# A change to a kernel

A Trainium2 kernel in raw Bass. Each change is traced through the code before it is run; then its result is given, and at the end why.

## The inputs

From the reference program:

~~~python
kernel_name = 'mk_lm_tower_d2_tok_ids512_r4_0073d5'
~~~

The reference program's inputs, by name, type and shape:

~~~text
x: int32 [2, 2048]
L0_tok_weight: float32 [8000, 128]
L0_attn_Wq: float32 [128, 128]
L0_attn_bq: float32 [128]
L0_attn_Wk: float32 [128, 128]
L0_attn_bk: float32 [128]
L0_attn_Wv: float32 [128, 128]
L0_attn_bv: float32 [128]
L0_attn_Wo: float32 [128, 128]
L0_attn_bo: float32 [128]
L0_ffn_Ins_tk: float32 [1, 16, 128]
L0_ffn_gate_w: float32 [128, 8]
L0_ffn_expert_w: float32 [8, 128, 128]
L0_ffn_expert_b: float32 [8, 128]
L0_ffn_gamma_w: float32 [8, 128]
L0_ffn_beta_w: float32 [8, 128, 128]
L0_ffn_rmod_w: float32 [128, 8]
L1_attn_qkv_w: float32 [384, 128]
L1_attn_qkv_b: float32 [384]
L1_attn_out_w: float32 [128, 128]
L1_attn_out_b: float32 [128]
L1_ffn_ln_g: float32 [128]
L1_ffn_ln_b: float32 [128]
L1_ffn_w_r: float32 [8, 128]
L1_ffn_b_r: float32 [8]
L1_ffn_W1: float32 [8, 128, 512]
L1_ffn_b1: float32 [8, 512]
L1_ffn_W2: float32 [8, 512, 128]
L1_ffn_b2: float32 [8, 128]
~~~

## The kernel

This version passes the check below. Parts that the changes do not touch are left out, as marked.

~~~python
from contextlib import ExitStack
import concourse.bass as bass
from concourse import mybir
ALU = mybir.AluOpType
ACT = mybir.ActivationFunctionType
AX = mybir.AxisListType
F32 = mybir.dt.float32
BF16 = mybir.dt.bfloat16
I32 = mybir.dt.int32
P = 128
BATCH = 2
SEQ = 2048
D = 128
HEADS = 8
DH = D // HEADS
TILES = BATCH * SEQ // P
BH = BATCH * HEADS
SEQ_TILES = SEQ // P
N = 512
CHUNKS = BATCH * SEQ // N
PER = N // P
E = 8
FF = 512
# ... lines 24 to 27 left out
ROWS = 2 * P
SORTED_TILES = (BEST * TOKENS - E) // ROWS + E
PER_PART = SORTED_TILES * ROWS // P
# ... lines 31 to 33 left out
PARTS = 3
Q_PART = (0, 0, 0, 1, 1, 2)
K_PART = (0, 1, 2, 0, 1, 0)
SLOTS = len(Q_PART)
SROWS = SLOTS * DH
MROW = SROWS
class Kit:
# ... lines 41 to 45 left out
    def lasting_sem(self, name):
        return self.ctx.enter_context(self.nc.semaphore(name))
    def sem(self, name):
        sem = self.nc.alloc_semaphore(name=name)
        self.phase.append(sem)
        return sem
    def end_phase(self):
        for sem in self.cleared:
            self.nc.release_semaphore(sem)
        for sem in self.phase:
            self.nc.gpsimd.sem_clear(sem)
        self.phase, self.cleared = [], self.phase
def gather(pool, k, ids_dram, table, h, ident, rows_in):
    pool.dma_start(k.ids[:, :], ids_dram[:, :]).then_inc(k.ids_in, 16)
    pool.memset(ident[:, :], 0.0).then_inc(k.blank, 1)
    pool.wait_ge(k.blank, 1)
    pool.affine_select(out=ident[:, :], in_=ident[:, :], compare_op=ALU.not_equal, fill=1.0,
                       base=0, pattern=[[-1, P]], channel_multiplier=1).then_inc(k.blank, 1)
    pool.wait_ge(k.ids_in, 16)
    for t in range(TILES):
        pool.indirect_dma_start(h[:, t, :], None, table[:, :],
# ... lines 67 to 79 stand in the diff
        def _(dve):
            if "vector" in at_start:
                at_start["vector"](dve)
            def moments_of(g):
                if rows_in is not None:
                    dve.wait_ge(rows_in[g], 16 * G)
                for t in range(g * G, g * G + G):
                    dve.bn_stats(stats[:, t, :], src[:, t, :]).then_inc(stats_done, 1)
                dve.wait_ge(stats_done, (g + 1) * G)
                for t in range(g * G, g * G + G):
                    dve.bn_aggr(mv[:, t, :], stats[:, t, :]).then_inc(moments, 1)
                dve.wait_ge(moments, (g + 1) * G)
                s = slice(g * G, g * G + G)
                dve.tensor_scalar(std[:, s], mv[:, s, 1], EPS, None, ALU.add).then_inc(var_ready, 1)
            def scales_of(g):
                s = slice(g * G, g * G + G)
                dve.wait_ge(std_ready, g + 1)
                dve.reciprocal(rstd[:, s], std[:, s]).then_inc(rstd_ready, 1)
                dve.wait_ge(rstd_ready, g + 1)
                dve.scalar_tensor_tensor(shift[:, s], mv[:, s, 0], -1.0, rstd[:, s], ALU.mult,
                                         ALU.mult).then_inc(shift_ready, 1)
            for g in range(groups):
                moments_of(g)
                if g:
                    scales_of(g - 1)
            scales_of(groups - 1)
        @block.gpsimd
# ... lines 107 to 150 stand in the diff
        @block.tensor
        def _(pe):
            for c in range(CHUNKS):
                x = xT[:, c * N:(c + 1) * N]
                if c >= 2:
                    pe.wait_ge(rest, 2 * (c - 1))
                for which in range(2):
                    pe.matmul(bank(c, which), w[:, which, :], x, start=True, stop=True).then_inc(made, 1)
                if c >= 2:
                    pe.wait_ge(v_taken, c - 1)
                for j in range(PER):
                    mm = pe.matmul(bank(c, 2)[:, j * P:(j + 1) * P], xT[:, c * N + j * P:c * N + (j + 1) * P],
                                   w[:, 2, :], start=True, stop=True)
                mm.then_inc(made, 1)
        @block.scalar
        def _(act):
# ... lines 167 to 173 stand in the diff
            first(0)
            for m in range(2 * CHUNKS):
                if m + 1 < 2 * CHUNKS:
                    first(m + 1)
                act.wait_ge(rest, m + 1)
                act.activation(part_ring[:, m % R, 1, :], rest_ring[:, m % R, :], ACT.Copy).then_inc(second_cut, 1)
        @block.vector
        def _(dve):
            def third(m):
                dve.wait_ge(second_cut, m + 1)
                dve.tensor_tensor(part_ring[:, m % R, 2, :], rest_ring[:, m % R, :], part_ring[:, m % R, 1, :],
                                  ALU.subtract).then_inc(third_cut, 1)
            for m in range(2 * CHUNKS):
                c, which = m // 2, m % 2
                dve.wait_ge(first_cut, m + 1)
                dve.scalar_tensor_tensor(rest_ring[:, m % R, :], bank(c, which), b[:, which:which + 1],
                                         part_ring[:, m % R, 0, :], ALU.add, ALU.subtract).then_inc(rest, 1)
                if m >= 1:
                    third(m - 1)
                if which == 1:
                    bi, t0 = c * PER // SEQ_TILES, c * PER % SEQ_TILES
                    dve.wait_ge(made, 3 * c + 3)
                    for j in range(PER):
                        vt = dve.tensor_tensor(
                            v_all[:, bi * HEADS:(bi + 1) * HEADS, t0 + j, :],
                            bank(c, 2)[:, j * P:(j + 1) * P].rearrange("p (h d) -> p h d", d=DH),
                            bv_row[:, :].rearrange("p (h d) -> p h d", d=DH), ALU.add)
                    vt.then_inc(v_taken, 1)
            third(2 * CHUNKS - 1)
        @block.sync
        def _(sp):
            for m in range(2 * CHUNKS):
                c, which = m // 2, m % 2
# ... lines 207 to 216 stand in the diff
    ST_LEAD = PV_LEAD + RING
    S_LEAD = ST_LEAD + G + 4
    NST, NS, SETS = 2, 4, 4
    ORDER = (("ST", 0), ("ST", 1), ("S", 0), ("S", 1), ("S", 2), ("S", 3), ("ST", 2), ("ST", 3))
    STEPS = SETS * G
# ... lines 222 to 228 stand in the diff
    st_ready, exp_done, pv_done = k.sem(tag + "st_ready"), k.sem(tag + "exp_done"), k.sem(tag + "pv_done")
    v_ready, o_copied, o_turned = k.sem(tag + "v_ready"), k.sem(tag + "o_copied"), k.sem(tag + "o_turned")
    o_rec, o_free, primed, h_done = k.sem(tag + "o_rec"), k.sem(tag + "o_free"), k.sem(tag + "primed"), k.sem(tag + "h_done")
    mx, negm, mrest, mparts, mturn, rec = k.mx, k.negm, k.mrest, k.mparts, k.mturn, k.rec
    heads = attn[:, :, :].rearrange("p (b t) (h d) -> p b t h d", b=BATCH, h=HEADS)
    class At:
        def __init__(self, i, tau, lead):
            self.s = tau + lead
            self.g = i * STEPS + self.s
            self.n = i * SETS + self.s // G
            self.in_head = self.s % G
    def rounds(eng, body):
        with eng.Fori(0, LOOPS) as i:
            body(i, False)
        body(LOOPS, True)
    def live(at, last, lead):
        return not last or at.s < STEPS
    def st_place(at, u):
        tail = at.g - (TOTAL - S_LEAD + ST_LEAD) if isinstance(at.g, int) else -1
        if tail < 0:
            return st_bank + u % NST, NST
        return st_bank + u, U if tail else (NST, NST, None, None)[u]
# ... lines 251 to 261 stand in the diff
                sp.wait_ge(m_out, (n + 1) * 16)
                rows = m_dram[s % 2].rearrange("(a t) (c r) -> c t a r", a=4, r=32)
# ... lines 264 to 272 stand in the diff
                    if not (last and j == SETS - 1):
# ... lines 274 to 287 stand in the diff
                q, key = at.in_head, u
                pe.matmul(banks[:, bank, :], q_st[0:SROWS, s, q * P:(q + 1) * P],
                          k_st[0:SROWS, s, key * N:(key + 1) * N], start=True, stop=True).then_inc(s_ready, 1)
            def scores_t(at, u):
                s = at.s // G % SETS
                if u == 0 and at.in_head == 0:
                    pe.wait_ge(mrow_in, (at.n + 1) * 16 * 4)
                bank, ago = st_place(at, u)
                if ago is None:
                    pe.wait_ge(s_used, TOTAL * U)
                elif not (isinstance(at.g, int) and at.g * U + u < ago):
                    pe.wait_ge(exp_done, at.g * U + (u - ago + 1))
                pe.matmul(banks[:, bank, :], k_st[0:MROW + PARTS, s, at.in_head * P:(at.in_head + 1) * P],
                          q_st[0:MROW + PARTS, s, u * N:(u + 1) * N], start=True, stop=True).then_inc(st_ready, 1)
            def values(at):
                two = at.s // G % 2
                if at.in_head == 0:
# ... lines 305 to 307 left out
                for u in range(U):
                    mm = pe.matmul(banks[32 * u:32 * u + 32, o_bank + two, :], v_st[:, two, at.in_head, :],
                                   probs[:, at.s % RING, u, :], start=at.in_head == 0, stop=at.in_head == G - 1)
                mm.then_inc(pv_done, 1)
            def turn(at):
                two = at.s // G % 2
                pe.wait_ge(o_copied, at.n + 1)
                for j in range(4):
                    mm = pe.transpose(banks[:, o_bank + two, j * P:(j + 1) * P], o_sb[:, two, j * P:(j + 1) * P], ident[:, :])
                mm.then_inc(o_turned, 1)
# ... lines 318 to 328 left out
            def body(i, last):
                for tau in range(STEPS):
                    fin, pv, st, s = (At(i, tau, lead) for lead in (0, PV_LEAD, ST_LEAD, S_LEAD))
# ... lines 332 to 338 left out
                    if fin.in_head == G - 1:
                        turn(fin)
            rounds(pe, body)
        @block.scalar
        def _(act):
            def exps(at):
                if not (isinstance(at.g, int) and at.g < RING):
                    act.wait_ge(pv_done, at.g - RING + 1)
                for u in range(U):
                    act.wait_ge(st_ready, at.g * U + u + 1)
                    act.activation(probs[:, at.s % RING, u, :], banks[:, st_place(at, u)[0], :], ACT.Exp,
                                   scale=scale).then_inc(exp_done, 1)
            def copy_out(at):
                two = at.s // G % 2
                act.wait_ge(pv_done, (at.n + 1) * G)
                act.activation(o_sb[:, two, :], banks[:, o_bank + two, :], ACT.Copy).then_inc(o_copied, 1)
            for g in range(ST_LEAD):
                exps(At(0, g, 0))
# ... lines 357 to 366 stand in the diff
            def maxima(at):
                two = at.s // G % 2
                for u in range(0, U, 2):
                    dve.wait_ge(s_ready, at.g * U + u + 2)
                    pair = banks[:, s_bank + u:s_bank + u + 2, :].rearrange("p b n -> p (b n)")
                    dve.tensor_reduce(mx[:, two, at.in_head, u // 2:u // 2 + 1], pair, AX.X, ALU.max).then_inc(s_used, 2)
            def head_maximum(at):
                two = at.s // G % 2
                dve.wait_ge(s_used, (at.n + 1) * G * U)
                dve.tensor_reduce(negm[:, two, :], mx[:, two, :, :], AX.X, ALU.max, negate=True).then_inc(mx_ready, 1)
            def turn_maximum(at):
                two = at.s // G % 2
                dve.wait_ge(m_cut, 3 * (at.n + 1))
                if not (isinstance(at.n, int) and at.n < 2):
                    dve.wait_ge(m_out, (at.n - 1) * 16)
                dve.transpose(mturn[:, two, :], mparts[:, two, :, :].rearrange("p c t -> p (c t)")).then_inc(m_turned, 1)
            def divide(at):
                two = at.s // G % 2
                dve.wait_ge(o_turned, at.n + 1)
                view = banks[:, o_bank + two, :].rearrange("p (j c r) -> p c j r", j=4, c=4)
                dve.reciprocal(rec[:, two, :, :], view[:, :, :, DH]).then_inc(o_rec, 1)
                dve.wait_ge(o_rec, at.n + 1)
                for c in range(4):
                    out = heads[:, bass.ds(at.n // HEADS, 1), 4 * c:4 * c + 4, bass.ds(at.n % HEADS, 1), :].rearrange(
# ... lines 391 to 396 left out
            dve.memset(k_st[MROW:MROW + PARTS, :, :], 1.0).then_inc(primed, 1)
# ... lines 398 to 404 left out
            def body(i, last):
                for tau in range(STEPS):
                    fin, s = At(i, tau, 0), At(i, tau, S_LEAD)
# ... lines 408 to 411 left out
                    before = At(i, tau, S_LEAD - 1)
# ... lines 413 to 418 left out
        def _(pool):
            def stage_v(n, two):
                src = v_all[:, bass.ds(n * SEQ_TILES, SEQ_TILES), :] if not isinstance(n, int) else \
                    v_all[:, n * SEQ_TILES:(n + 1) * SEQ_TILES, :]
                pool.wait_ge(h_done, 2)
                pool.tensor_copy(v_st[:, two, :, 0:DH], src).then_inc(v_ready, 1)
            def cut_maximum(n, two):
# ... lines 426 to 430 left out
                part = [mparts[:, two, p, 0:SEQ_TILES] for p in range(PARTS)]
                pool.tensor_tensor(part[0], negm[:, two, :], nothing, ALU.add).then_inc(m_cut, 1)
                pool.wait_ge(m_cut, 3 * n + 1)
                pool.tensor_tensor(mrest[:, two, :], negm[:, two, :], part[0], ALU.subtract).then_inc(m_cut2, 1)
                pool.wait_ge(m_cut2, n + 2)
                pool.tensor_tensor(part[1], mrest[:, two, :], nothing, ALU.add).then_inc(m_cut, 1)
                pool.wait_ge(m_cut, 3 * n + 2)
                pool.tensor_tensor(part[2], mrest[:, two, :], part[1], ALU.subtract).then_inc(m_cut, 1)
            pool.memset(v_st[:, :, :, :], 0.0).then_inc(h_done, 1)
            pool.wait_ge(h_done, 1)
            pool.memset(v_st[:, :, :, DH:DH + 1], 1.0).then_inc(h_done, 1)
            stage_v(0, 0)
            stage_v(1, 1)
            for c in range(CHUNKS):
                x = h[:, c * PER:(c + 1) * PER, :]
                pool.tensor_tensor(x, x, bo_row[:, :].unsqueeze(1).to_broadcast([P, PER, P]), ALU.add).then_inc(h_done, 1)
            cut_maximum(0, 0)
            def body(i, last):
                for j in range(SETS):
# ... lines 450 to 452 left out
                    if not (last and j >= SETS - 2):
                        pool.wait_ge(pv_done, (n + 1) * G)
                        stage_v(n + 2, j % 2)
            rounds(pool, body)
def project_out(nc, k, tag, attn, wo, h, banks, ident, turned_sb):
    turned, copied, made, added = k.sem(tag + "turned"), k.sem(tag + "copied"), k.sem(tag + "made"), k.sem(tag + "added")
    with nc.Block() as block:
        @block.tensor
        def _(pe):
            def turn(c):
                if c >= 2:
                    pe.wait_ge(copied, c - 1)
                for j in range(PER):
                    mm = pe.transpose(banks[:, c % 2, j * P:(j + 1) * P], attn[:, c * PER + j, :], ident[:, :])
                mm.then_inc(turned, 1)
            def mult(c):
                pe.wait_ge(copied, c + 1)
                if c >= 2:
                    pe.wait_ge(added, c - 1)
                for j in range(PER):
                    mm = pe.matmul(banks[:, 2 + c % 2, j * P:(j + 1) * P], turned_sb[:, c % 2, j * P:(j + 1) * P],
                                   wo, start=True, stop=True)
                mm.then_inc(made, 1)
            turn(0)
            for c in range(CHUNKS):
                if c + 1 < CHUNKS:
                    turn(c + 1)
                mult(c)
        @block.scalar
        def _(act):
            for c in range(CHUNKS):
                act.wait_ge(turned, c + 1)
                if c >= 2:
                    act.wait_ge(made, c - 1)
                act.activation(turned_sb[:, c % 2, :], banks[:, c % 2, :], ACT.Copy).then_inc(copied, 1)
        @block.vector
        def _(dve):
            for c in range(CHUNKS):
                dve.wait_ge(made, c + 1)
# ... lines 492 to 512 stand in the diff
                if c >= 2:
                    pe.wait_ge(copied, c - 1)
                for j in range(PER):
                    mm = pe.transpose(banks[0:E, 1 + c % 2, j * P:(j + 1) * P], weights[:, c * PER + j, :], ident[:, :])
                mm.then_inc(turned, 1)
        @block.scalar
        def _(act):
            act.wait_ge(shift_ready, 1)
            act.activation(ex, shifted, ACT.Exp).then_inc(ex_ready, 1)
            for c in range(CHUNKS if weights_t is not None else 0):
                act.wait_ge(turned, c + 1)
                act.activation(weights_t[:, c * N:(c + 1) * N], banks[0:E, 1 + c % 2, :], ACT.Copy).then_inc(copied, 1)
        @block.vector
        def _(dve):
            n = [0]
            def then(ins):
# ... lines 529 to 536 stand in the diff
            dve.tensor_scalar(pick, shifted, 0.0, None, ALU.is_ge).then_inc(shift_ready, 1)
            dve.wait_ge(shift_ready, 1)
            rank = k.rank[:, :].unsqueeze(1).to_broadcast([P, TILES, E])
            then(dve.tensor_tensor(score, pick, rank, ALU.mult))
            then(dve.tensor_reduce(top, score, AX.X, ALU.max))
            then(dve.tensor_tensor(sel1, score, wide(top), ALU.is_equal))
            then(dve.scalar_tensor_tensor(logits, sel1, -BIG, shifted, ALU.mult, ALU.add))
            then(dve.tensor_reduce(top, logits, AX.X, ALU.max))
            then(dve.tensor_tensor(pick, logits, wide(top), ALU.is_equal))
            then(dve.tensor_tensor(score, pick, rank, ALU.mult))
            then(dve.tensor_reduce(top, score, AX.X, ALU.max))
            then(dve.tensor_tensor(pick, score, wide(top), ALU.is_equal))
            then(dve.tensor_tensor(both, sel1, pick, ALU.add))
            dve.wait_ge(ex_ready, 1)
            then(dve.tensor_tensor(score, both, ex, ALU.mult))
            then(dve.tensor_reduce(den, ex if all_experts else score, AX.X, ALU.add))
            then(dve.reciprocal(top, den))
            dve.tensor_tensor(weights[:, :, :], score, wide(top), ALU.mult).then_inc(w_ready, 1)
        if blank_slots is not None:
            slots_dram, rows_sb = blank_slots
            zeroed = k.sem(tag + "zeroed")
            @block.gpsimd
            def _(pool):
                pool.memset(rows_sb[:, :, :], 0.0).then_inc(zeroed, 1)
                pool.wait_ge(zeroed, 1)
                pool.tensor_copy(rows_sb[:, :, D:D + 1], k.pad_dst.unsqueeze(2)).then_inc(zeroed, 1)
            @block.sync
            def _(sp):
                sp.wait_ge(zeroed, 2)
                sp.dma_start(slots_dram.rearrange("(p j) c -> p j c", p=P), rows_sb[:, :, :]).then_inc(k.slots_blank, 16)
def mixture_constants(k, ins, w16, expert_b, beta_w, banks, loaded):
    mean, mean_wide, mean_diag, sixteenth = k.ins_mean, k.mean_wide, k.mean_diag, k.sixteenth
    set_, mean_made, mean_out, wide_ready, made, done = (k.sem("c_" + s) for s in ("set", "mean", "mean_out", "wide", "made", "done"))
    def vector(dve):
# ... lines 571 to 580 left out
        dve.tensor_scalar(mean_wide[:, :], mean_wide[:, :], mean[:, :], None, ALU.mult).then_inc(wide_ready, 1)
        for e in range(E):
            dve.tensor_copy(mean_diag[:, e, e:e + 1], mean[:, :]).then_inc(wide_ready, 1)
        dve.wait_ge(made, 3)
        dve.tensor_copy(k.gamma_router[:, :], banks[:, 5, 0:2 * E]).then_inc(done, 1)
        dve.tensor_copy(k.gamma_col[:, :], banks[0:E, 6, 0:1]).then_inc(done, 1)
        dve.wait_ge(done, 2)
        dve.scalar_tensor_tensor(k.offsets[:, :], expert_b, k.gamma_col[:, :], banks[0:E, 7, 0:D],
                                 ALU.mult, ALU.add).then_inc(done, 1)
    def tensor(pe):
# ... lines 591 to 594 left out
        pe.matmul(banks[:, 5, 0:2 * E], mean_wide[:, :], w16, start=True, stop=True).then_inc(made, 1)
        pe.matmul(banks[0:E, 6, 0:1], w16[:, 0:E], mean[:, :], start=True, stop=True).then_inc(made, 1)
        for e in range(E):
            mm = pe.matmul(banks[0:E, 7, 0:D], mean_diag[:, e, :], beta_w[:, e, :], start=e == 0, stop=e == E - 1)
        mm.then_inc(made, 1)
    return {"vector": vector, "tensor": tensor}
def mix_linear(nc, k, xT, expert_w, comb, comb_t, offsets, h, banks, scaled_sb, half_sum):
    made, offset_made, off_done, taken = k.sem("l_made"), k.sem("l_offset"), k.sem("l_offdone"), k.sem("l_taken")
    cg_ready, scaled, paired, summed, added = (k.sem("l_" + s) for s in ("cg", "scaled", "paired", "summed", "added"))
    cg = k.route[:, 0, :, :]
    EH = E // 2
    SLOT = 3
    with nc.Block() as block:
        @block.tensor
        def _(pe):
            for t in range(TILES):
                if t % PER == 0:
# ... lines 612 to 614 left out
                    for j in range(PER):
                        mm = pe.matmul(banks[:, 6 + c % 2, j * P:(j + 1) * P], comb_t[:, (t + j) * P:(t + j + 1) * P],
                                       offsets, start=True, stop=True)
                    mm.then_inc(offset_made, 1)
                for half in range(2):
                    if t >= SLOT:
                        pe.wait_ge((taken, scaled)[half], (t - SLOT + 1) * EH)
                    pe.matmul(banks[:, 2 * (t % SLOT) + half, :], xT[:, t * P:(t + 1) * P],
                              expert_w[:, half * N:(half + 1) * N], start=True, stop=True).then_inc(made, 1)
        @block.scalar
        def _(act):
            act.wait_ge(cg_ready, 1)
            for t in range(TILES):
# ... lines 628 to 630 left out
                for e in range(EH):
                    act.activation(scaled_sb[:, t % 2, e, :], banks[:, 2 * (t % SLOT) + 1, e * D:(e + 1) * D], ACT.Copy,
                                   scale=cg[:, t, EH + e:EH + e + 1]).then_inc(scaled, 1)
        @block.gpsimd
        def _(pool):
# ... lines 636 to 645 left out
        def _(dve):
# ... lines 647 to 672 left out
        self.i, self.first, self.slot = i, first, first % 4
    def index(self, add=0):
        return self.i * 4 + (self.first + add)
    def use(self, add=0):
# ... lines 677 to 690 left out
def mix_mlp(nc, k, rows_sb, slots_dram, y_dram, experts, b2, gain, bias, gates, gates_t, y, h, out, banks, ident, bufs):
# ... lines 692 to 694 left out
    step, row_sums, counts_made = k.sem("m_step"), k.sem("m_row_sums"), k.sem("m_counts")
    experts_known, slots_known, doubled, sent = (k.sem("m_" + n) for n in ("experts", "slots", "doubled", "sent"))
    turned, gates_out, off_made, off_done = (k.sem("m_" + n) for n in ("g_turned", "g_out", "offset", "off_done"))
    base, gate_ready = k.sem("m_base"), k.sem("m_gate")
# ... lines 699 to 702 left out
    added, stored = k.sem("m_added"), k.sem("m_stored")
# ... lines 704 to 710 left out
    with nc.Block() as block:
        @block.vector
        def _(dve):
            n = [0]
            def then(ins):
                n[0] += 1
                ins.then_inc(step, 1)
                dve.wait_ge(step, n[0])
            row_sum, at, tiles, end = (k.small[:, i, :] for i in range(4))
# ... lines 720 to 765 left out
            def body(tile):
# ... lines 767 to 769 left out
                if ahead.known(SORTED_TILES):
                    if isinstance(tile.i, int):
                        rows = k.tile_expert[:, ahead.first:ahead.first + 1]
                    else:
                        rows = k.tile_expert[:, bass.ds(ahead.index(), 1)]
# ... lines 775 to 794 left out
        def _(pe):
# ... lines 796 to 798 left out
            def offsets(c):
# ... lines 800 to 802 left out
                for j in range(PER):
                    t = c * PER + j
                    mm = pe.matmul(banks[:, 4 + c % 2, j * P:(j + 1) * P], gates_t[:, t * P:(t + 1) * P], b2,
                                   start=True, stop=True)
                mm.then_inc(off_made, 1)
            for c in range(CHUNKS):
                if c >= 2:
                    pe.wait_ge(gates_out, c - 1)
                for j in range(PER):
                    mm = pe.transpose(banks[0:E, 2 + c % 2, j * P:(j + 1) * P], gates[:, c * PER + j, :], ident[:, :])
# ... lines 813 to 818 left out
            def turn(tile):
                pe.wait_ge(row_in[tile.slot], tile.use(1) * 16)
                for f in range(HALVES):
                    mm = pe.transpose(banks[:, tile.first % 2, f * P:(f + 1) * P], row_ring[:, tile.slot, f, 0:D], ident[:, :])
                mm.then_inc(z_turned, 1)
            def project_up(tile):
# ... lines 825 to 827 left out
                for f in range(FC):
                    mm = pe.matmul(banks[:, 2 + tile.first % 2 * 2 + f // 2, f % 2 * ROWS:(f % 2 + 1) * ROWS],
# ... lines 830 to 832 left out
            def project_down(tile):
# ... lines 834 to 837 left out
                for half in range(HALVES):
                    for f in range(FC):
                        mm = pe.matmul(banks[:, 6 + tile.first % 2, half * P:(half + 1) * P],
# ... lines 841 to 854 left out
        def _(act):
# ... lines 856 to 861 left out
            def body(tile):
                if tile.first >= 2:
                    act.wait_ge(down, tile.index(-1))
                for f in range(FC):
                    if f % 2 == 0:
                        act.wait_ge(up, tile.index() * (FC // 2) + (f // 2 + 1))
                    act.activation(hid[:, tile.first % 2, f, :],
                                   banks[:, 2 + tile.first % 2 * 2 + f // 2, f % 2 * ROWS:(f % 2 + 1) * ROWS], ACT.Gelu,
                                   bias=weight_ring[tile.slot][:, 2 * FF + f:2 * FF + f + 1]).then_inc(act_done, 1)
            sorted_tiles(act, body)
        @block.gpsimd
        def _(pool):
# ... lines 874 to 877 left out
            def weights_of(tile):
                rows = expert_rows[:, tile.slot:tile.slot + 1]
# ... lines 880 to 890 left out
            for t in range(TILES):
                for which in range(BEST):
                    pool.indirect_dma_start(slots_dram[:, :], bass.IndirectOffsetOnAxis(ap=slot_ids[:, which, t:t + 1], axis=0),
                                            rows_sb[:, which * TILES + t, :], None).then_inc(sent, 16)
            for c in range(CHUNKS):
                x = h[:, c * PER:(c + 1) * PER, :]
                pool.tensor_tensor(x, x, y[:, c * PER:(c + 1) * PER, :], ALU.add).then_inc(base, 1)
            def send_back(tile):
                pool.wait_ge(y_copied, tile.index(1) * 2)
                settle(1, tile)
                for half in range(HALVES):
                    pool.indirect_dma_start(y_dram[:, :], bass.IndirectOffsetOnAxis(ap=ids[:, tile.slot, half:half + 1], axis=0),
                                            y_ring[:, tile.slot, half * P:(half + 1) * P], None).then_inc(y_out[tile.slot], 16)
# ... lines 904 to 915 left out
        def _(sp):
            sp.wait_ge(sent, 16 * BEST * TILES)
            def body(tile):
                if tile.first >= 4:
                    sp.wait_ge(y_copied, tile.index(-3) * 2)
                if isinstance(tile.i, int):
                    rows = slot_rows[:, tile.first, :, :]
                else:
                    rows = slot_rows[:, bass.ds(tile.index(), 1), :, :].rearrange("p s f c -> p (s f) c")
                sp.dma_start(row_ring[:, tile.slot, :, :], rows).then_inc(row_in[tile.slot], 16)
            sorted_tiles(sp, body)
            for s in range(4):
                sp.wait_ge(y_out[s], 16 * HALVES * used(s))
            for g in range(TILES // FINAL):
                s = slice(g * FINAL, (g + 1) * FINAL)
                sp.dma_start(best_y[:, s, :], token_rows[:, 0, s, :]).then_inc(best_in[g], 16)
                sp.dma_start(second_y[:, s, :], token_rows[:, 1, s, :]).then_inc(second_in[g], 16)
            for g in range(TILES // FINAL):
                s = slice(g * FINAL, (g + 1) * FINAL)
                sp.wait_ge(added, 2 * (g + 1) * FINAL)
                sp.dma_start(tokens[:, s, :], h[:, s, :]).then_inc(stored, 16)
            sp.wait_ge(stored, 16 * (TILES // FINAL))
def program(nc, ids, table, attn_w, attn_b, bv, bo, ins, gate_w, expert_w, expert_b, gamma_rmod, beta_w,
            ln_gb, w_r, b_r, experts, b2, shape_consts, out):
    with ExitStack() as ctx:
        k = Kit(nc, ctx)
        h, y = k.sbuf("h", [P, TILES, D]), k.sbuf("y", [P, TILES, D])
        xT = k.sbuf("xT", [P, TILES * P])
        v_all, attn = k.sbuf("v_all", [P, BH * SEQ_TILES, DH]), k.sbuf("attn", [P, TILES, D])
        q_st, k_st = k.sbuf("q_st", [P, 4, SEQ], BF16), k.sbuf("k_st", [P, 4, SEQ], BF16)
        probs = k.sbuf("probs", [P, 2, 4, N])
        v_st, o_sb = k.sbuf("v_st", [P, 2, SEQ_TILES, 32]), k.sbuf("o_sb", [P, 2, N])
        ident = k.sbuf("ident", [P, P])
        k.stats, k.mv = k.sbuf("stats", [P, TILES, 6]), k.sbuf("mv", [P, TILES, 2])
        k.std, k.rstd, k.shift = (k.sbuf(name, [P, TILES]) for name in ("std", "rstd", "shift"))
        k.ids, k.ids_in, k.blank = k.sbuf("ids", [P, TILES], I32), k.lasting_sem("ids_in"), k.lasting_sem("blank")
# ... lines 952 to 956 left out
        k.route = k.sbuf("route", [P, 6, TILES, E])
        k.top, k.den, k.rank = k.sbuf("top", [P, TILES]), k.sbuf("den", [P, TILES]), k.sbuf("rank", [P, E])
        weights = k.sbuf("weights", [P, TILES, E])
        w_sb, b_sb = k.sbuf("w_sb", [P, 2, 4, D]), k.sbuf("b_sb", [P, 2, 2])
        bv_row, bo_row = k.sbuf("bv_row", [P, 2, D]), k.sbuf("bo_row", [P, 2, D])
        ins_sb, w16 = k.sbuf("ins_sb", [16, D]), k.sbuf("w16", [P, 2 * E])
        router = k.sbuf("router", [P, 2, E])
        eb_sb, br_row, b2_sb = k.sbuf("eb_sb", [E, D]), k.sbuf("br_row", [P, E]), k.sbuf("b2_sb", [E, D])
        ln_sb = k.sbuf("ln_sb", [P, 2])
        k.ins_mean, k.mean_wide, k.mean_diag = k.sbuf("ins_mean", [P, 1]), k.sbuf("mean_wide", [P, P]), k.sbuf("mean_diag", [P, E, E])
        k.sixteenth, k.gamma_router = k.sbuf("sixteenth", [16, 1]), k.sbuf("gamma_router", [P, 2 * E])
        k.gamma_col, k.offsets = k.sbuf("gamma_col", [E, 1]), k.sbuf("offsets", [E, D])
        ew_sb = k.sbuf("ew_sb", [P, E * D])
        rows_sb = k.sbuf("rows_sb", [P, PER_PART, D + 1])
        consts = k.sbuf("consts", [P, shape_consts.shape[1]])
        widths = (P, COUNT_STEPS, SORTED_TILES, 1, BEST * TILES, PER_PART)
        starts = [sum(widths[:i]) for i in range(len(widths))]
        k.lower, k.count_steps, k.tile_index, k.partition, k.token_dst, k.pad_dst = (
            consts[:, a:a + w] for a, w in zip(starts, widths))
        k.ones, k.small, k.over = k.sbuf("ones", [P, P]), k.sbuf("small", [P, 4, E]), k.sbuf("over", [P, E, COUNT_STEPS])
        k.past, k.tile_expert = k.sbuf("past", [P, SORTED_TILES, E - 1]), k.sbuf("tile_expert", [P, SORTED_TILES])
        k.expert_rows, k.slot_ids = k.sbuf("expert_rows", [P, 4], I32), k.sbuf("slot_ids", [P, BEST, TILES], I32)
        k.slot_of, k.gate_of = k.sbuf("slot_of", [P, BEST, TILES]), k.sbuf("gate_of", [P, BEST, TILES])
        k.dst_ids, k.slots_blank = k.sbuf("dst_ids", [P, 4, ROWS // P], I32), k.lasting_sem("slots_blank")
        banks = ctx.enter_context(nc.psum_tensor("banks", [P, 8, N], F32))
        m_dram = nc.dram_tensor("m_rows", [2, P, PARTS * 32], BF16).ap()
# ... lines 983 to 989 stand in the diff
        z = rows_sb[:, 0:TILES, 0:D]
        v_flat = v_all[:, :, :].rearrange("p t d -> p (t d)")
        q_f32, k_f32 = (st[:, :, :].rearrange("p s n -> p (s n)").bitcast(F32) for st in (q_st, k_st))
        early = [(ins_sb[:, :], ins), (w16[:, :], gamma_rmod), (eb_sb[:, :], expert_b), (beta_sb, beta_w),
                 (w_sb[:, :, :, :], attn_w), (b_sb[:, :, :], attn_b), (router[:, 0, :], gate_w)]
# ... lines 995 to 1000 stand in the diff
            for dst, src in early:
                sp.dma_start(dst, src).then_inc(early_in, 16)
            for dst, src in late:
                sp.dma_start(dst, src).then_inc(late_in, 16)
            sp.wait_ge(early_in, 16 * len(early))
            sp.wait_ge(late_in, 16 * len(late))
        start = mixture_constants(k, ins_sb[:, :], w16[:, :], eb_sb[:, :], beta_sb, banks, (early_in, 16 * len(early)))
# ... lines 1008 to 1029 stand in the diff
                           k_f32.rearrange("p (s e d) -> p s e d", e=2, d=D))
# ... lines 1031 to 1039 stand in the diff
        bufs = (weight_ring,
                v_flat[:, 2 * W_ROW:2 * W_ROW + 4 * R_ROW].rearrange("p (s f c) -> p s f c", s=4, c=D + 1),
                q_f32[:, 0:4 * ROWS].rearrange("p (s n) -> p s n", s=4),
                q_f32[:, 4 * ROWS:4 * ROWS + 2 * FC * ROWS].rearrange("p (s f n) -> p s f n", s=2, f=FC),
                q_f32[:, (4 + 2 * FC) * ROWS:(8 + 2 * FC) * ROWS].rearrange("p (s n) -> p s n", s=4),
                xT[:, :].rearrange("p (t d) -> p t d", d=D),
                probs[:, :, :, :].rearrange("p a b n -> p (a b n)").rearrange("p (t d) -> p t d", d=D))
        mix_mlp(nc, k, rows_sb, slots_dram, y_dram, experts, b2_sb[:, :], ln_sb[:, 0:1], ln_sb[:, 1:2], weights, wt, y, h, out, banks, ident, bufs)
def shape_consts(np):
    p = np.arange(P).reshape(P, 1)
    rows = lambda x: np.broadcast_to(x, (P, len(x)))
    parts = [p < np.arange(P), rows(ROWS * np.arange(COUNT_STEPS)), rows(np.arange(SORTED_TILES)), p,
             np.arange(BEST * TILES) * P + p, BEST * TOKENS + p * PER_PART + np.arange(PER_PART)]
    return np.concatenate([np.asarray(x, np.float32) for x in parts], axis=1)
def kernel(**inputs):
# ... lines 1055 to 1058 left out
    qkv = a["L1_attn_qkv_w"].reshape(HEADS, 3, DH, D).transpose(1, 3, 0, 2).reshape(3, D, D)
    qkv_b = a["L1_attn_qkv_b"].reshape(HEADS, 3, DH).transpose(1, 0, 2).reshape(3, D)
# ... lines 1061 to 1092 left out
~~~

## The check

Each version is built for the chip and then run in the instruction-level simulator with its race detector on. The run must end, and the outputs must be finite and agree with the reference within bounds. A version can fail by a data race, a semaphore race, a deadlock, NaN or inf, wrong values, a read of memory that it has not written, or a refusal by the build. The simulator fills memory that was never written with NaN and refuses most reads of bytes that still belong to an earlier tile.

## Change 1, to the kernel above

~~~diff
--- before.py
+++ after.py
@@ -67,13 +67,16 @@
                                 bass.IndirectOffsetOnAxis(ap=k.ids[:, t:t + 1], axis=0)).then_inc(rows_in[t // LN_GROUP], 16)
 LN_GROUP = 8
 def layer_norm(nc, k, tag, src, dst, banks, ident, xT=None, gain=None, bias=None, rows_in=None,
-               at_start=None):
+               at_start=None, router=None):
     G = LN_GROUP
     groups = TILES // G
     stats, mv, std, rstd, shift = k.stats, k.mv, k.std, k.rstd, k.shift
     stats_done, moments, var_ready = k.sem(tag + "stats"), k.sem(tag + "moments"), k.sem(tag + "var")
     std_ready, rstd_ready, shift_ready = k.sem(tag + "std"), k.sem(tag + "rstd"), k.sem(tag + "shift")
-    normed, turned, copied = k.sem(tag + "normed"), k.sem(tag + "turned"), k.sem(tag + "copied")
+    turned, copied = k.sem(tag + "turned"), k.sem(tag + "copied")
+    by_pool, by_act = k.sem(tag + "by_pool"), k.sem(tag + "by_act")
+    pool_tiles = [] if rows_in is not None else list(range(0, TILES, 2))
+    act_tiles = [t for t in range(TILES) if t not in pool_tiles]
     at_start = at_start or {}
     with nc.Block() as block:
         @block.vector
@@ -107,44 +110,69 @@
         def _(pool):
             if "gpsimd" in at_start:
                 at_start["gpsimd"](pool)
-            for g in range(groups):
-                pool.wait_ge(shift_ready, g + 1)
-                for t in range(g * G, g * G + G):
-                    pool.tensor_scalar(dst[:, t, :], src[:, t, :], rstd[:, t:t + 1], shift[:, t:t + 1],
-                                       ALU.mult, ALU.add).then_inc(normed, 1)
+            for t in pool_tiles:
+                pool.wait_ge(shift_ready, t // G + 1)
+                pool.tensor_scalar(dst[:, t, :], src[:, t, :], rstd[:, t:t + 1], shift[:, t:t + 1],
+                                   ALU.mult, ALU.add).then_inc(by_pool, 1)
         @block.scalar
         def _(act):
-            for g in range(groups):
+            def root(g):
                 s = slice(g * G, g * G + G)
                 act.wait_ge(var_ready, g + 1)
                 act.activation(std[:, s], std[:, s], ACT.Sqrt).then_inc(std_ready, 1)
-            for c in range(CHUNKS if xT is not None else 0):
-                act.wait_ge(turned, c + 1)
-                out = xT[:, c * N:(c + 1) * N]
-                if gain is None:
-                    act.activation(out, banks[:, c % 4, :], ACT.Copy).then_inc(copied, 1)
-                else:
-                    act.activation(out, banks[:, c % 4, :], ACT.Identity, bias=bias, scale=gain).then_inc(copied, 1)
+            def copies(g):
+                for c in range(g * G // PER, (g + 1) * G // PER if xT is not None else 0):
+                    act.wait_ge(turned, c + 1)
+                    out = xT[:, c * N:(c + 1) * N]
+                    if gain is None:
+                        act.activation(out, banks[:, c % 4, :], ACT.Copy).then_inc(copied, 1)
+                    else:
+                        act.activation(out, banks[:, c % 4, :], ACT.Identity, bias=bias, scale=gain).then_inc(copied, 1)
+            root(0)
+            for g in range(groups):
+                if g + 1 < groups:
+                    root(g + 1)
+                act.wait_ge(shift_ready, g + 1)
+                for t in act_tiles:
+                    if t // G == g:
+                        act.activation(dst[:, t, :], src[:, t, :], ACT.Identity, bias=shift[:, t:t + 1],
+                                       scale=rstd[:, t:t + 1]).then_inc(by_act, 1)
+                if g:
+                    copies(g - 1)
+            copies(groups - 1)
         @block.tensor
         def _(pe):
             if "tensor" in at_start:
                 at_start["tensor"](pe)
+            def logits(c):
+                pe.wait_ge(copied, c + 1)
+                for t in range(c * PER, (c + 1) * PER):
+                    pe.matmul(banks[:, 4, t * E:(t + 1) * E], xT[:, t * P:(t + 1) * P], router, start=True, stop=True)
             for c in range(CHUNKS if xT is not None else 0):
-                pe.wait_ge(normed, (c + 1) * PER)
+                for done, tiles in ((by_pool, pool_tiles), (by_act, act_tiles)):
+                    if tiles:
+                        pe.wait_ge(done, sum(t < (c + 1) * PER for t in tiles))
                 if c >= 4:
                     pe.wait_ge(copied, c - 3)
                 for j in range(PER):
                     mm = pe.transpose(banks[:, c % 4, j * P:(j + 1) * P], dst[:, c * PER + j, :], ident[:, :])
                 mm.then_inc(turned, 1)
+                if router is not None and c >= 2:
+                    logits(c - 2)
+            if router is not None:
+                logits(CHUNKS - 2)
+                logits(CHUNKS - 1)
         @block.sync
         def _(sp):
             if "sync" in at_start:
                 at_start["sync"](sp)
-def project_qkv(nc, k, tag, xT, w, b, bv_row, parts_dram, v_all, banks, part_ring, rest_ring):
+def project_qkv(nc, k, tag, xT, w, b, bv_row, parts_dram, v_all, banks, part_ring, rest_ring, load_stacks):
     R = 4
+    PER_BATCH = 2 * CHUNKS // BATCH
     made, first_cut, rest, second_cut = k.sem(tag + "made"), k.sem(tag + "cut1"), k.sem(tag + "rest"), k.sem(tag + "cut2")
     third_cut, v_taken = k.sem(tag + "cut3"), k.sem(tag + "v_taken")
-    stored = [k.sem(tag + f"stored{s}") for s in range(R)]
+    stored = k.parts_stored
+    assert CHUNKS // BATCH * 2 % R == 0
     def bank(c, which):
         return banks[:, (c % 2) * 3 + which, :]
     with nc.Block() as block:
@@ -167,7 +195,7 @@
             def first(m):
                 c, which = m // 2, m % 2
                 if m >= R:
-                    act.wait_ge(stored[m % R], 16 * (m // R))
+                    act.wait_ge(stored[(m - R) // PER_BATCH][m % R], 16 * ((m - R) % PER_BATCH // R + 1 + k.layer * (PER_BATCH // R)))
                 act.wait_ge(made, 3 * c + which + 1)
                 act.activation(part_ring[:, m % R, 0, :], bank(c, which), ACT.Identity,
                                bias=b[:, which:which + 1]).then_inc(first_cut, 1)
@@ -207,10 +235,19 @@
                 bi, col = c * N // SEQ, c * N % SEQ
                 sp.wait_ge(third_cut, m + 1)
                 sp.dma_start(parts_dram[which, :, bi * P:(bi + 1) * P, col:col + N].rearrange("s p n -> p s n"),
-                             part_ring[:, m % R, :, :]).then_inc(stored[m % R], 16)
-            for s in range(R):
-                sp.wait_ge(stored[s], 16 * (2 * CHUNKS // R))
-def attention(nc, k, tag, scale, parts_dram, q_st, k_st, v_all, v_st, probs, o_sb, attn, h, bo_row, banks, ident, m_dram):
+                             part_ring[:, m % R, :, :]).then_inc(stored[bi][m % R], 16)
+                if m == PER_BATCH + 3:
+                    for s in range(R):
+                        sp.wait_ge(stored[0][s], 16 * PER_BATCH // R * (k.layer + 1))
+                    load_stacks(sp, 0, 0)
+def stack_loader(k, parts_dram, q_st, k_st):
+    def load_stacks(sp, n, s):
+        for rows, order, which in ((q_st, Q_PART, 0), (k_st, K_PART, 1)):
+            for slot, part in enumerate(order):
+                sp.dma_start(rows[slot * DH:(slot + 1) * DH, s, :],
+                             parts_dram[which, part, bass.ds(n * DH, DH), :]).then_inc(k.stack_in[s], 16)
+    return load_stacks
+def attention(nc, k, tag, scale, parts_dram, q_st, k_st, v_all, v_st, probs, o_sb, attn, h, bo_row, banks, ident, m_dram, load_stacks):
     U = 4
     G = SEQ_TILES
     PV_LEAD, RING = 1, 2
@@ -222,7 +259,8 @@
     LOOPS = BH // SETS - 1
     TOTAL = BH * G
     st_bank, s_bank, o_bank = 0, NST, NST + NS
-    made = [k.sem(tag + f"stack_in{s}") for s in range(SETS)]
+    made = k.stack_in
+    before = k.layer * (BH // SETS)
     mrow_in, m_out = k.sem(tag + "mrow_in"), k.sem(tag + "m_out")
     s_ready, s_used, mx_ready = k.sem(tag + "s_ready"), k.sem(tag + "s_used"), k.sem(tag + "mx_ready")
     m_cut, m_cut2, m_turned = k.sem(tag + "m_cut"), k.sem(tag + "m_cut2"), k.sem(tag + "m_turned")
@@ -251,11 +289,6 @@
     with nc.Block() as block:
         @block.sync
         def _(sp):
-            def load(n, s):
-                for rows, order, which in ((q_st, Q_PART, 0), (k_st, K_PART, 1)):
-                    for slot, part in enumerate(order):
-                        sp.dma_start(rows[slot * DH:(slot + 1) * DH, s, :],
-                                     parts_dram[which, part, bass.ds(n * DH, DH), :]).then_inc(made[s], 16)
             def mrows(n, s):
                 sp.wait_ge(m_turned, n + 1)
                 sp.dma_start(m_dram[s % 2], mturn[:, s % 2, :]).then_inc(m_out, 16)
@@ -264,9 +297,11 @@
                 for a in range(4):
                     sp.dma_start(q_st[MROW:MROW + PARTS, s, :].rearrange("p (t a r) -> p t a r", a=4, r=32)[:, :, a, :],
                                  rows[:, 0:SEQ_TILES, a, :]).then_inc(mrow_in, 16)
-            for s in range(SETS):
-                load(s, s)
+            for s in range(1, SETS):
+                load_stacks(sp, s, s)
             mrows(0, 0)
+            for s in range(4):
+                sp.wait_ge(k.parts_stored[BATCH - 1][s], 16 * (k.layer + 1) * (2 * CHUNKS // BATCH // 4))
             def body(i, last):
                 for j in range(SETS):
                     n = i * SETS + j
@@ -274,14 +309,14 @@
                         mrows(n + 1, (j + 1) % SETS)
                     if not last:
                         sp.wait_ge(st_ready, (n + 1) * G * U)
-                        load(n + SETS, j)
+                        load_stacks(sp, n + SETS, j)
             rounds(sp, body)
         @block.tensor
         def _(pe):
             def scores(at, u):
                 s = at.s // G % SETS
                 if u == 0 and at.in_head == 0:
-                    pe.wait_ge(made[s], (at.n // SETS + 1 if isinstance(at.n, int) else at.n // SETS + 1) * 16 * 2 * SLOTS)
+                    pe.wait_ge(made[s], (at.n // SETS + (1 + before)) * 16 * 2 * SLOTS)
                 bank = s_bank + u % NS
                 if not (isinstance(at.g, int) and at.g * U + u < NS):
                     pe.wait_ge(s_used, at.g * U + (u - NS + 1))
@@ -357,10 +392,10 @@
             def body(i, last):
                 for tau in range(STEPS):
                     fin, st = At(i, tau, 0), At(i, tau, ST_LEAD)
+                    if fin.in_head == G - 1:
+                        copy_out(fin)
                     if live(st, last, ST_LEAD):
                         exps(st)
-                    if fin.in_head == G - 1:
-                        copy_out(fin)
             rounds(act, body)
         @block.vector
         def _(dve):
@@ -492,21 +527,17 @@
                 x = h[:, c * PER:(c + 1) * PER, :]
                 dve.tensor_tensor(x, banks[:, 2 + c % 2, :].rearrange("p (t d) -> p t d", t=PER), x,
                                   ALU.add).then_inc(added, 1)
-def route(nc, k, tag, xT, w_router, offset_row, all_experts, banks, weights, ident, weights_t, blank_slots=None):
+def route(nc, k, tag, offset_row, all_experts, banks, weights, ident, weights_t, blank_slots=None):
     logits, shifted, ex, pick, score, sel1 = (k.route[:, i, :, :] for i in range(6))
     both = logits
     top, den = k.top[:, :], k.den[:, :]
-    step, logit_ready, ex_ready = k.sem(tag + "step"), k.sem(tag + "logits"), k.sem(tag + "ex")
+    step, ex_ready = k.sem(tag + "step"), k.sem(tag + "ex")
     shift_ready, w_ready, turned, copied = k.sem(tag + "shift"), k.sem(tag + "w"), k.sem(tag + "turned"), k.sem(tag + "copied")
     def wide(x):
         return x.unsqueeze(2).to_broadcast([P, TILES, E])
     with nc.Block() as block:
         @block.tensor
         def _(pe):
-            for t in range(TILES):
-                mm = pe.matmul(banks[:, 0, t * E:(t + 1) * E], xT[:, t * P:(t + 1) * P], w_router,
-                               start=True, stop=True)
-            mm.then_inc(logit_ready, 1)
             if weights_t is not None:
                 pe.wait_ge(w_ready, 1)
             for c in range(CHUNKS if weights_t is not None else 0):
@@ -529,8 +560,7 @@
                 n[0] += 1
                 ins.then_inc(step, 1)
                 dve.wait_ge(step, n[0])
-            dve.wait_ge(logit_ready, 1)
-            then(dve.tensor_tensor(logits, banks[:, 0, 0:TILES * E].rearrange("p (t e) -> p t e", e=E),
+            then(dve.tensor_tensor(logits, banks[:, 4, 0:TILES * E].rearrange("p (t e) -> p t e", e=E),
                                    offset_row.unsqueeze(1).to_broadcast([P, TILES, E]), ALU.add))
             then(dve.tensor_reduce(top, logits, AX.X, ALU.max))
             then(dve.tensor_tensor(shifted, logits, wide(top), ALU.subtract))
@@ -983,7 +1013,9 @@
         parts_dram = nc.dram_tensor("qk_parts", [2, PARTS, BATCH * P, SEQ], BF16).ap()
         slots_dram = nc.dram_tensor("slots", [SORTED_TILES * ROWS, D + 1], F32).ap()
         y_dram = nc.dram_tensor("expert_rows_out", [BEST * TOKENS + SORTED_TILES * ROWS, D], F32).ap()
-        part_ring = k_st[:, 0:3, :].rearrange("p s n -> p (s n)").rearrange("p (r s n) -> p r s n", r=4, s=PARTS)
+        rows_flat = rows_sb[:, :, :].rearrange("p j c -> p (j c)")
+        part_ring = rows_flat[:, 0:4 * PARTS * N // 2].bitcast(BF16).rearrange("p (r s n) -> p r s n", r=4, s=PARTS)
+        load_stacks = stack_loader(k, parts_dram, q_st, k_st)
         rest_ring = probs[:, 0, :, :]
         beta_sb = probs[:, :, :, :].rearrange("p a b n -> p (a b n)")[:, 0:E * D].rearrange("p (e d) -> p e d", e=E)
         wt = attn[0:E, :, :].rearrange("p t d -> p (t d)")
@@ -995,6 +1027,8 @@
         early += [(row[:, l, :], b[l].partition_broadcast(P)) for row, b in ((bv_row, bv), (bo_row, bo)) for l in range(2)]
         late = [(router[:, 1, :], w_r), (b2_sb[:, :], b2), (br_row[:, :], b_r.partition_broadcast(P)), (ln_sb[:, :], ln_gb),
                 (ew_sb[:, :], expert_w), (consts[:, :], shape_consts)]
+        k.stack_in = [k.lasting_sem(f"stack_in{s}") for s in range(4)]
+        k.parts_stored = [[k.lasting_sem(f"parts_stored{b}_{s}") for s in range(4)] for b in range(BATCH)]
         early_in, late_in = k.lasting_sem("early_in"), k.lasting_sem("late_in")
         rows_in = [k.lasting_sem(f"rows_in{g}") for g in range(TILES // LN_GROUP)]
         def load(sp):
@@ -1008,22 +1042,23 @@
         start["sync"] = load
         start["gpsimd"] = lambda pool: gather(pool, k, ids, table, h, ident, rows_in)
         for l in range(2):
-            tag = f"a{l}_"
+            tag, k.layer = f"a{l}_", l
             layer_norm(nc, k, tag + "n", h, y, banks, ident, xT, rows_in=None if l else rows_in,
                        at_start=None if l else start)
             k.end_phase()
             project_qkv(nc, k, tag + "p", xT, w_sb[:, l], b_sb[:, l], bv_row[:, l], parts_dram,
-                        v_all[:, :, :].rearrange("p (b t) d -> p b t d", b=BH), banks, part_ring, rest_ring)
+                        v_all[:, :, :].rearrange("p (b t) d -> p b t d", b=BH), banks, part_ring, rest_ring,
+                        load_stacks)
             k.end_phase()
             attention(nc, k, tag, SCALES[l], parts_dram, q_st, k_st, v_all, v_st, probs, o_sb, attn, h,
-                      bo_row[:, l], banks, ident, m_dram)
+                      bo_row[:, l], banks, ident, m_dram, load_stacks)
             k.end_phase()
             project_out(nc, k, tag + "o", attn, w_sb[:, l, 3, :], h, banks, ident, o_sb)
             k.end_phase()
             if l == 0:
-                layer_norm(nc, k, "f0_n", h, y, banks, ident, xT)
+                layer_norm(nc, k, "f0_n", h, y, banks, ident, xT, router=router[:, 0, :])
                 k.end_phase()
-                route(nc, k, "f0_r", xT, router[:, 0, :], k.gamma_router[:, E:2 * E], True, banks, weights, ident, wt,
+                route(nc, k, "f0_r", k.gamma_router[:, E:2 * E], True, banks, weights, ident, wt,
                       blank_slots=(slots_dram, rows_sb))
                 k.end_phase()
                 mix_linear(nc, k, xT, ew_sb, weights, wt, k.offsets[:, :], h, banks, q_f32.rearrange("p (s e d) -> p s e d", e=PER, d=D),
@@ -1031,9 +1066,10 @@
                 k.end_phase()
         layer_norm(nc, k, "f1_n", h, y, banks, ident)
         k.end_phase()
-        layer_norm(nc, k, "f1_m", y, z, banks, ident, xT, gain=ln_sb[:, 0:1], bias=ln_sb[:, 1:2])
+        layer_norm(nc, k, "f1_m", y, z, banks, ident, xT, gain=ln_sb[:, 0:1], bias=ln_sb[:, 1:2],
+                   router=router[:, 1, :])
         k.end_phase()
-        route(nc, k, "f1_r", xT, router[:, 1, :], br_row[:, :], False, banks, weights, ident, None)
+        route(nc, k, "f1_r", br_row[:, :], False, banks, weights, ident, None)
         k.end_phase()
         W_ROW, R_ROW = experts.shape[1], ROWS // P * (D + 1)
         weight_ring = [flat[:, at:at + W_ROW] for flat in (v_flat, k_f32) for at in (0, W_ROW)]
~~~

### Trace

1. Hunks in diff order.
 - `layer_norm`: adds `router`. `normed` becomes `by_pool`/`by_act`, with even tiles on GpSimd and odd on ScalarE, or every tile on ScalarE when `rows_in` is given. ScalarE interleaves `root`, normalising and `copies`. PE adds router logits in bank 4.
 - `project_qkv`: `stored` becomes the lasting `k.parts_stored[batch][slot]`. SP loads stack 0 at m == 11. The final wait on all stores goes.
 - `stack_loader`: the former `load`, incrementing the lasting `k.stack_in`.
 - `attention`: `made = k.stack_in` with offset `before`; loads start at s = 1; batch 1 is waited after `mrows(0, 0)`; `copy_out` moves ahead of `exps`.
 - `route`: its logits matmuls and `logit_ready` go; VectorE reads bank 4.
 - `program`: `part_ring` moves from `k_st` to `rows_sb`; 12 lasting semaphores; `k.layer`.

2. Interleave in `layer_norm`. ScalarE runs root 0, root 1, wait `shift_ready` 1, group 0; then root 2, wait 2, group 1, `copies(0)` for c = 0, 1; last `copies(3)` for c = 6, 7. VectorE runs moments 0, moments 1, scales 0, moments 2, scales 1, so root g+1 never depends on ScalarE work placed after it. PE at c = 2 transposes and then `logits(0)` waits `copied` 1, which comes from `copies(0)` and needs only chunks 0 and 1 turned. At c = 4 it needs `copied` 1 and group 2, then `logits(2)` waits `copied` 3 from `copies(1)`. At the end 7 and 8 come from `copies(3)`. No cycle.

3. PE counts. With both lists, c = 0 waits 2 and 2, c = 7 waits 16 and 16. With `rows_in`, `pool_tiles` is empty and `by_act` goes 4, 8, ..., 32. With `xT` None, `range(2*g, 0)` is empty. ACT Identity takes per-partition `bias` and `scale` operands, a form that the `gain` branch already contains, and the affine matches.

4. The removed `normed` wait carried something besides `dst`. What orders PE's read of `ident` in the first `layer_norm`? The writer is GpSimd: `pool.affine_select(out=ident...).then_inc(k.blank, 1)`. Only `pool.wait_ge(k.blank, 1)` is printed, and that covers the memset, not the select. Before the change GpSimd's tensor_scalars followed the select on that engine, and PE waited for their completions through `normed`. Now, in layer 0, `pool_tiles = []`, so GpSimd runs no instruction there after the gathers, and PE waits for `by_act` alone.

5. Does another chain reach the select's completion? `by_act` goes back through `shift_ready` and VectorE to `rows_in[g]`, incremented by the gather DMAs. GpSimd issues those after the select, but issue is not completion. The Trainium skill (GPSIMD Engine Reference) says that a core starts the next Pool instruction when its own share is done while others may still write, and that only a wait on the completion semaphore gates. So a gather can be issued and land without the `ident` rows being proved written. `pool.wait_ge(k.ids_in, 16)` concerns the ids DMA. The code itself puts a wait between memset and select on one engine, so it does not take program order as completion. No printed line waits for `k.blank` at 2; lines 591 to 594 (PE's start work) and 571 to 580 are left out. On the printed lines the transposes' read of `ident` is unordered with the select's write.

6. Bank 4 logits. They span 256 fp32 columns in one bank, each with `start=True`. That clears written bits, not data, and nothing accumulates. `copies` reads banks 0 to 3 only. The last logits carry no increment, and `route` reads them in the next block; `project_qkv` likewise reads `xT` across a block boundary with no `copied` wait, so the kernel leans on the block's end for engine completion. Routers are loaded in the first block, where SP waits for both lists.

7. Store counts. PER_BATCH is 8. m = 4 waits `stored[0][0]` at 16, m = 8 waits it at 32, m = 12 waits `stored[1][0]` at 16, and layer 1 adds 32. At m = 11 SP waits 32*(layer+1) on batch 0, all of whose stores (m up to 7) are issued. The load reads rows 0 to 15 of batch 0; stores in flight write rows 128 on. Batch 1 is awaited before any load with n >= 8. The sums agree.

8. `stack_in`: 12 DMAs of 16 give 192 per load, four loads per slot and layer. Layer 1 starts at 768, and `before` = 4 asks 5*192 = 960 first. Within a layer a slot reloads only after `st_ready`, so no two of its loads there share a count.

9. `copy_out` first: at tau it waits `pv_done` tau+1, weaker than the tau+2 that `exps` for step tau+3 waits. PE issues `values` of step tau in the prior trip by its lead of 1. `turn` then needs less than before. This reorder holds.

10. `part_ring` needs 3072 of 78*129 = 10062 floats, so it fits. Is `rows_sb` free in layer 1? The f0 `route` starts a DMA from it that increments `slots_blank`, and no printed wait on that semaphore lies between there and ScalarE's writes in the second `project_qkv`. Parts of `mix_linear` are left out, and the older `z` write also needed an ordering, so a wait may stand there. This stays a second, undecided exposure.

11. Weighing. Counts, capacity and deadlock checks come out clean. The earliest weakness is `ident` in layer 0, whose only printed path to PE vanished with `normed`; the later `rows_sb` reuse is the same kind. Finite data in time is likely in simulation, so the forecast is a reported data race on `ident`, with doubt left by the omitted start lines and by how the detector treats a DMA issued behind the select.

Verdict before the run: it fails with a data race (chance of passing: 37 in 100).

### Result

The version failed with a data race.

~~~text
RaceCondition: Single-core race (core 0)
READ(ident) without proper synchronization with prior op WRITE(ident) which is Pool instruction #8, but this READ is only synchronized with Pool instructions through #6.
Prior Instruction I-183 :  PL TensorScalarAffineSelect out=[dt.float32@ident_set:[[128, 128], [1, 128]]] in=[R[Pool_val_1065353216_184], dt.float32@ident_set:[[128, 128], [1, 128]]] base=0 pattern=[[-1, 128]] channel_multiplier=1 compare_op=AluOpType.not_equal fill_value=nan  update:S[blank]++1
Current Instruction I-362 :  PE Matmult wait:S[a0_nby_act]>=4 out=[dt.float32@banks_set:[[4096, 128], [1, 128]]] in=[dt.float32@ident_set:[[128, 128], [1, 128]], dt.float32@y_set:[[4096, 128], [1, 128]]] start_tensor_calc=True stop_tensor_calc=True is_transpose=True tile_size=(128, 128) tile_position=(0, 0) 
~~~

## Trying a fix

Steps 4 and 5 found it: I-183, Pool #8, is the select; I-362, the transpose behind `a0_nby_act` >= 4, is ordered only through Pool #6. PE must wait for `blank` at 2. Step 10's `rows_sb` reuse lacks a printed wait too, so ScalarE waits for `slots_blank`.

~~~diff
--- before.py
+++ after.py
@@ -145,4 +145,5 @@
             if "tensor" in at_start:
                 at_start["tensor"](pe)
+                pe.wait_ge(k.blank, 2)
             def logits(c):
                 pe.wait_ge(copied, c + 1)
@@ -200,4 +201,6 @@
                 act.activation(part_ring[:, m % R, 0, :], bank(c, which), ACT.Identity,
                                bias=b[:, which:which + 1]).then_inc(first_cut, 1)
+            if k.layer:
+                act.wait_ge(k.slots_blank, 16)
             first(0)
             for m in range(2 * CHUNKS):
~~~

The memset and the select each add 1 to `blank`, so 2 covers the select before the first transpose, and later blocks inherit that order. The blanking DMA adds 16 to `slots_blank` before layer 1, so neither wait can deadlock. Both semaphores are lasting and are never cleared in the printed lines. The remaining risk is a hidden fault in the early stack 0 loads or a left-out line that touches the moved buffers. Chance of passing: 80 in 100.

The patched version passed the check.

The run confirms that the wait for `blank` at 2 cures the reported race; the patched version was not run on a chip. The `slots_blank` wait was not tested alone, so its need is unproven. PE's transposes can no longer overlap the select, nor can ScalarE's first layer 1 ring write overlap the blanking DMA. "adds 16 to `slots_blank` before layer 1" is not guaranteed: the DMA is issued in layer 0 and may complete later.

## Why change 1 failed

The rule comes from the message and the Trainium skill (GPSIMD Engine Reference): with no drain or barrier between, only a wait on the completion of the write, or of a later Pool compute instruction, orders the reader, be it the reader's own wait or one that reaches it through a chain of waits.

Before the change `normed` supplied that. Each Q7 core takes its queue in order, and the select and the tensor_scalars both start at partition 0 over 128 partitions, so their completion covered the select.

On a chip the read comes only after a gather, statistics and normalising, so actual harm is unclear and not run.

The trace in hindsight. Steps 4 and 5 decided it, and they hold.

The doubts about left-out start lines and about DMAs issued behind the select are settled: neither supplied an order.

Step 10's second exposure, `rows_sb` reused as `part_ring`, rested on left-out `mix_linear` lines. The patched version closes it with `act.wait_ge(k.slots_blank, 16)` in layer 1, before ScalarE's first write. Whether the check would have reported it without that wait is not run.

To carry over. When work moves off an engine and its semaphore wait goes, list every earlier write of that engine the wait also covered, such as a constant built at start, and find the wait that now covers each reader.
